# A change to a kernel

A Trainium2 kernel in raw Bass. Each change is traced through the code before it is run; then its result is given, and at the end why.

## The inputs

From the reference program:

~~~python
kernel_name = 'mk_flamingo_gated_d2_seqx_r8_be4e16'
~~~

The reference program's inputs, by name, type and shape:

~~~text
x: float32 [4, 512, 128]
ctx_1024: float32 [4, 77, 128]
mask_SxS2_ik0: int32 [512, 77]
g_xattn: float32 [2]
g_ffn: float32 [2]
L0_xattn_Wq: float32 [128, 128]
L0_xattn_Wkv: float32 [128, 256]
L0_xattn_Wo: float32 [128, 128]
L0_xattn_bo: float32 [128]
L0_ffn_Wr: float32 [128, 8]
L0_ffn_br: float32 [8]
L0_ffn_W1: float32 [8, 128, 256]
L0_ffn_b1: float32 [8, 256]
L0_ffn_W2: float32 [8, 256, 128]
L0_ffn_b2: float32 [8, 128]
L1_xattn_Wq: float32 [128, 128]
L1_xattn_bq: float32 [128]
L1_xattn_Wk: float32 [128, 128]
L1_xattn_bk: float32 [128]
L1_xattn_Wv: float32 [128, 128]
L1_xattn_bv: float32 [128]
L1_xattn_Wo: float32 [128, 128]
L1_xattn_bo: float32 [128]
L1_ffn_w_gate: float32 [8, 128]
L1_ffn_w_gate_proj: float32 [8, 256, 128]
L1_ffn_w_up_proj: float32 [8, 256, 128]
L1_ffn_w_down_proj: float32 [8, 128, 256]
~~~

## The kernel

This version passes the check below. Parts that the changes do not touch are left out, as marked.

~~~python
from contextlib import ExitStack
import concourse.bass as bass
from concourse import mybir
F32 = mybir.dt.float32
F32R = mybir.dt.float32r
BF16 = mybir.dt.bfloat16
I32 = mybir.dt.int32
ALU = mybir.AluOpType
ACT = mybir.ActivationFunctionType
AX = mybir.AxisListType
P = 128
D = 128
LAYERS = 2
NB, SEQ, KEYS = 4, 512, 77
TPB = SEQ // P
NT = NB * TPB
TOKENS = NB * SEQ
HEADS, HD = 16, 8
GROUPS, HPG = 4, 4
GK = HPG * KEYS
KT = 3
KROWS = 103
KSIZE = [min(KROWS, GK - KROWS * j) for j in range(KT)]
NS = KT * GROUPS
SCALE = float(HD) ** -0.5
EPS = 1e-5
E, HID = 8, 256
# ... lines 28 to 30 left out
SLOTS = 8
ROWS = 14
SHORT = 4
LAG_UP, LAG_DOWN, LAG_OUT = 1, 3, 4
CHOICES = [1, 2]
PARTS = 4
PART_NB = 2
PART_TOKENS = PART_NB * SEQ
TILES = [(PART_TOKENS * CHOICES[p // 2] + E * (P - 1)) // P for p in range(PARTS)]
FIRST = [sum(TILES[:p]) for p in range(PARTS)]
REGION = PART_TOKENS + P
# ... lines 42 to 48 stand in the diff
NOROW = 1 << 20
C_ID, C_COS, C_SIN = 0, P, P + SEQ
C_HM = C_SIN + SEQ
C_HMV = C_HM + HPG
C_U = C_HMV + KT * 32
C_DESC = C_U + P
C_EB = C_DESC + E
C_K128 = C_EB + E
C_LT = C_K128 + EXPERT_BLOCKS
C_J = C_LT + E * E
C_END = C_J + max(TILES)
# ... lines 60 to 63 left out
W_BQ = W_BR + E
W_BK = W_BQ + 1
W_END = W_BK + 1
SCORE_BANKS, RING = 2, 3
AUG_KEY = 32
AT = {
    "gather": 0, "results": 0, "stats": -26, "normalise": -25, "bias": 9, "maxima": -12, "turn": -22, "project": -20, "high": -19, "low": -19,
    "split": -3, "augment": -2, "weigh0": 5, "weigh1": 9, "weigh2": 13, "sums": 13, "den": 15, "widen": 15, "rden": 17,
# ... lines 72 to 77 stand in the diff
}
LAST = NS * (NB - 1)
SECOND = 95
RETURNED_FRONT = [
# ... lines 82 to 88 stand in the diff
UNITS_ALONE = [2] * 8
FRONT = {"stats", "normalise", "turn", "project", "high", "low"}
SECOND_FRONT = 6
TILE_AT = [51, 70, SECOND + 51, SECOND + 77]
WEIGHTS_AHEAD, ROWS_AHEAD = 5, 7
RETURN_AT = TILE_AT[2] + TILES[2] + LAG_OUT + 4
END = TILE_AT[3] + TILES[3] + LAG_OUT
STEPS = range(AT["stats"], END + 2 * NB + 1)
KEYS_AT = [-21, LAST + 12]
KEYS_SPREAD_AT = [-18, LAST + 14]
VALUES_AT = [[-2, -1, 0], [LAST + 26, LAST + 28, LAST + 30]]
BLOCKS_BY_ACT_AT = [-17, LAST + 25]
BLOCKS_BY_DVE_AT = [-17, LAST + 27]
SET_UP_AT = -14
MASK_AT = -5
def at_step(n, stage):
    l, b = divmod(n, NB)
    if l and stage in RETURNED_FRONT[b]:
# ... lines 107 to 112 stand in the diff
def score_tiles(k):
    return [(NB * l + (k - SECOND * l) // NS, (k - SECOND * l) % NS) for l in range(LAYERS) if 0 <= k - SECOND * l < NB * NS]
def max_units(k):
    found = []
    for n in range(LAYERS * NB):
        units = UNITS_ALONE if n == NB else UNITS
        i = k - at_step(n, "maxima")
        if 0 <= i < len(units):
            found += [(n, sum(units[:i]) + u) for u in range(units[i])]
    return found
def part_of(n):
    return n // PART_NB
def plans(k):
    return [p for p in range(PARTS) if at_step(PART_NB * p + PART_NB - 1, "plan") == k]
def tile_steps(k):
    return [(p, k - TILE_AT[p]) for p in range(PARTS) if 0 <= k - TILE_AT[p] <= TILES[p] - 1 + LAG_OUT]
def layer_of(j):
    return int(j >= FIRST[2])
def bcast(ap, axis, n):
    ap = ap.unsqueeze(axis)
    shape = list(ap.shape)
    shape[axis] = n
    return ap.broadcast_to(shape)
def two_layers(nc, x_in, ctx_in, ctxk_in, mask_in, gates_in, w0_in, w1_in, f0_in, f1_in, const_in, aug_in, ids_in, pad_in, out):
    w_in, f_in = [w0_in, w1_in], [f0_in, f1_in]
    with ExitStack() as ctx:
        def sb(name, shape, dt=F32):
            return ctx.enter_context(nc.sbuf_tensor(name, shape, dt))
        def pb(name):
# ... lines 142 to 148 stand in the diff
        ident = cst[:, C_ID:C_ID + P]
        cos, sin = cst[:, C_COS:C_COS + SEQ], cst[:, C_SIN:C_SIN + SEQ]
        hm = cst[:, C_HM:C_HM + HPG]
        hmv = cst[:, C_HMV:C_HMV + KT * 32].rearrange("p (j c) -> p j c", j=KT)
        desc, ebase = cst[:, C_DESC:C_DESC + E], cst[:, C_EB:C_EB + E]
        probs = sb("probs", [P, NS, SEQ])
        fw = sb("fw", [P, SLOTS, max(FW)])
        spare = probs[:, :, :].rearrange("p s c -> p (s c)")
# ... lines 157 to 159 left out
        pad = sb("pad", [P, PAY])
# ... lines 161 to 197 left out
        mv2 = sb("mv2", [P, TPB, 2])
        ve2 = sb("ve2", [P, TPB])
        rstd2 = sb("rstd2", [P, TPB])
        pay = [sb(f"pay{c}", [P, 2 * TPB, PAY]) for c in range(2)]
        nT2 = sb("nT2", [P, SEQ])
        lg = sb("lg", [P, TPB, E])
        lg2 = sb("lg2", [P, TPB, E])
        wt = sb("wt", [P, TPB, E])
        wm = sb("wm", [P, TPB])
# ... lines 207 to 212 stand in the diff
        expd = sb("expd", [P, TPB, E])
        se = sb("se", [P, TPB])
        re = sb("re", [P, TPB])
        rk = sb("rk", [P, TPB, E])
        ginv = sb("ginv", [P, TPB])
        slotf = sb("slotf", [P, TPB])
        slot = [sb(f"slot{c}", [P, NT], I32) for c in range(2)]
        gt = sb("gt", [P, E, EXPERT_BLOCKS])
        tiles = sb("tiles", [P, E])
        cumx = sb("cumx", [P, E, E])
        cum = sb("cum", [P, E])
        le = sb("le", [P, max(TILES), E])
        let = sb("let", [P, max(TILES), E])
        ej = sb("ej", [P, max(TILES)])
        kj = sb("kj", [P, max(TILES)])
        bj = sb("bj", [P, max(TILES)])
        meta = [sb(f"meta{p}", [1, 2, TILES[p]], I32) for p in range(PARTS)]
        pad_row = sb("pad_row", [1, E])
        pad_at = [sb(f"pad_at{p}", [1, E], I32) for p in range(PARTS)]
        xt = sb("xt", [P, ROWS, PAY])
# ... lines 233 to 243 left out
        zeros = xt[:, 0, 0:D]
        up_bank = ps_s
        turn_bank = [ps_n, ps_d]
        vtmp = [yin[0], [probs[:, NS // 2 + j, :] for j in range(KT)]]
# ... lines 248 to 256 left out
        padded, filled, s_zero = [None, None, sem("padded2"), sem("padded3")], [sem(f"filled{p}") for p in range(PARTS // 2)], sem("s_zero")
# ... lines 258 to 272 left out
        var2, rstd2_ok, nrm2_ok, pay_tr, nT2_ok = sem("var2"), sem("rstd2_ok"), sem("nrm2_ok"), sem("pay_tr"), sem("nT2_ok")
        pay2_ok = sem("pay2_ok")
        sh_ok, ex_ok, ohs_ok, slot_ok, scattered = sem("sh_ok"), sem("ex_ok"), sem("ohs_ok"), sem("slot_ok"), [sem(f"scattered{n}") for n in range(LAYERS * NB)]
        meta_ok = sem("meta_ok")
        s_dve, s_act, s_pool = sem("s_dve"), sem("s_act"), sem("s_pool")
        w_ld, r_ld = [sem(f"w_ld{i}") for i in range(SLOTS)], [sem(f"r_ld{i}") for i in range(ROWS)]
        f_bank, f_xT, f_up, f_hid = sem("f_bank"), sem("f_xT"), sem("f_up"), sem("f_hid")
        f_th, f_silu, f_y = sem("f_th"), sem("f_silu"), sem("f_y")
        f_put = [sem(f"f_put{i}") for i in range(ROWS)]
        y_ld = [[[sem(f"y_ld{l}_{b}_{c}") for c in range(CHOICES[l])] for b in range(NB)] for l in range(LAYERS)]
        x_ok, o_put = sem("x_ok"), sem("o_put")
# ... lines 284 to 289 stand in the diff
            def __init__(self, n=0):
                self.n = n
            def next(self):
                self.n += 1
                return self.n - 1
        def turn_step(p, t):
            return sum(TILES[q] + LAG_DOWN for q in range(p)) + t
# ... lines 297 to 303 left out
        def last_tiles(p):
            return range(FIRST[p] + TILES[p] - ROWS, FIRST[p] + TILES[p])
        def weights_of(j):
            return fw[:, j % SLOTS, :]
        def rows_of(j):
            return xt[:, j % ROWS, :]
        def return_at(b):
            return RETURN_AT + 3 * b if b < PART_NB else END + b
        @block.sync
        def _(sp):
# ... lines 314 to 327 left out
            def spread_q(n):
                if n >= 3:
                    sp.wait_ge(sc_full, NS * (n - 2))
# ... lines 331 to 337 left out
            def dummy_rows():
                sp.wait_ge(ld_pad, 16)
                for p in range(PARTS // 2, PARTS):
                    sp.dma_start(routed[p][DUMMY * P:(DUMMY + 1) * P, :], pad[:, :]).then_inc(padded[p], 16)
            def pad_rows(p):
                sp.wait_ge(pad_ok, p - PARTS // 2 + 1)
                _, offsets = nc.values_load_multi_w_load_instructions(
                    pad_at[p][0:1, :], engines=(mybir.EngineType.SP,), min_val=0, max_val=(DUMMY - 1) * P * PAY,
                    skip_runtime_bounds_check_because="no expert has more rows than a part has tokens")
                for e in range(E):
                    at = offsets[e]
                    sp.dma_start(routed[p].rearrange("k c -> (k c)")[bass.ds(at, P * PAY)].rearrange("(p c) -> p c", p=P), pad[:, :]).then_inc(padded[p], 16)
            weights_at, rows_from = [{}, {}, {}, {}], [{}, {}, {}, {}]
            def offsets(p, row, t, count, last):
                _, values = nc.values_load_multi_w_load_instructions(
                    meta[p][0:1, row, t:t + count], engines=(mybir.EngineType.SP,), min_val=0, max_val=last,
                    skip_runtime_bounds_check_because="plan clamps it")
                return {t + i: v for i, v in enumerate(values)}
            def load_weights(p, t):
                l, j = p // 2, FIRST[p] + t
                if t == 0:
                    sp.wait_ge(meta_ok, p + 1)
                    if p == 0:
                        for q in range(PARTS // 2):
                            sp.wait_ge(filled[q], 16)
                if t % SLOTS == 0:
                    weights_at[p].update(offsets(p, 0, t, min(SLOTS, TILES[p] - t), (E - 1) * P * FW[l]))
                if j >= SLOTS:
                    sp.wait_ge(f_y, j - SLOTS + 1)
# ... lines 367 to 374 stand in the diff
                    if p // 2:
                        sp.wait_ge(padded[p], 16 * (E + 1))
                if j >= ROWS:
# ... lines 378 to 384 stand in the diff
                sp.wait_ge(f_y, j + 1)
                sp.dma_start(tile_rows(p, t), rows_of(j)[:, 0:D]).then_inc(r_ld[j % ROWS], 16)
            def load_results(b):
                p = part_of(NB + b)
                if b % PART_NB == 0:
                    for j in last_tiles(p):
                        sp.wait_ge(*returned(j))
                    sp.wait_ge(pv_ok, KT * NB * LAYERS)
                for c in range(CHOICES[1]):
                    src = expert_out[c * TOKENS + b * SEQ:c * TOKENS + (b + 1) * SEQ, :].rearrange("(t p) d -> p t d", p=P)
                    if not c:
                        sp.wait_ge(x_ok, b + 1)
                    sp.dma_start(yin[c][b].rearrange("p (t c) -> p t c", c=D), src).then_inc(y_ld[1][b][c], 16)
# ... lines 398 to 400 left out
            for k in STEPS:
# ... lines 402 to 407 left out
                    if k == return_at(b) + 5:
                        store(b)
                for p in range(PARTS):
                    planned = at_step(PART_NB * p + PART_NB - 1, "plan")
                    if p < 2 and LAG_OUT <= k - TILE_AT[p] < TILES[p] + LAG_OUT:
                        keep_tile(p, k - TILE_AT[p] - LAG_OUT)
                    for t in range(TILES[p]):
# ... lines 415 to 421 stand in the diff
                    if n == 1:
                        sp.dma_start(w[1][:, :], w_in[1]).then_inc(ld_w[1], 16)
                        dummy_rows()
            sp.wait_ge(o_put, 16 * NB)
        @block.gpsimd
        def _(pool):
            chain = Count()
            def link(ins):
                ins.then_inc(s_pool, 1)
                pool.wait_ge(s_pool, chain.next() + 1)
# ... lines 432 to 436 left out
            for p in range(PARTS):
                last = nc.gpsimd.memset(run[p][:, 0, :], 0.0)
            last.then_inc(s_const, 1)
            def power(var, ve_, rstd_, done, n):
                pool.wait_ge(var, n + 1)
                link(nc.gpsimd.tensor_scalar(ve_[:, :], (mv if var is var1 else mv2)[:, :, 1], EPS, None, ALU.add))
                nc.gpsimd.tensor_tensor(rstd_[:, :], ve_[:, :], half[:, :], ALU.pow).then_inc(done, 1)
            def add_q(n):
# ... lines 445 to 447 left out
                nc.gpsimd.tensor_tensor(qr1[:, :], qr1[:, :], qr2[:, :], ALU.add).then_inc(q_ok, 1)
            def add_bias(n):
                l, b = divmod(n, NB)
                pool.wait_ge(s_tgbo, l + 1)
                pool.wait_ge(nrm_ok, n + 1)
                xb = x[:, b * TPB:(b + 1) * TPB, :]
                nc.gpsimd.tensor_tensor(xb, xb, bcast(tgbo[l][:, :], 1, TPB), ALU.add).then_inc(xb_ok, 1)
# ... lines 455 to 461 stand in the diff
                        pool.wait_ge(pay2_ok, n - NB + 1)
                for c in range(CHOICES[l]):
# ... lines 464 to 475 stand in the diff
            def put_tile(p, t):
                j = FIRST[p] + t
                pool.wait_ge(f_y, j + 1)
                pool.indirect_dma_start(
                    out=expert_out, out_offset=bass.IndirectOffsetOnAxis(ap=rows_of(j)[:, D:D + 1].bitcast(I32), axis=0),
                    in_=rows_of(j)[:, 0:D], in_offset=None, bounds_check=last_row, oob_is_err=False).then_inc(f_put[j % ROWS], 16)
            def gather(b):
                p = part_of(b)
                if b % PART_NB == 0:
# ... lines 485 to 488 left out
                for i in range(TPB):
                    t = b * TPB + i
                    pool.indirect_dma_start(
                        out=yin[0][b][:, i * D:(i + 1) * D], out_offset=None,
                        in_=routed[p], in_offset=bass.IndirectOffsetOnAxis(ap=slot[0][:, t:t + 1], axis=0)).then_inc(y_ld[0][b][0], 16)
            for k in STEPS:
                for n in due("project", k):
                    if n < NB:
                        add_q(n)
                for n in due("stats", k):
                    power(var1, ve, rstd, rstd1_ok, n)
                    if n == 0:
                        nc.gpsimd.memset(zeros, 0.0).then_inc(s_zero, 1)
                for n in due("bias", k):
                    add_bias(n)
                for n in due("stats2", k):
                    power(var2, ve2, rstd2, rstd2_ok, n)
# ... lines 506 to 508 left out
                for i in range(TPB):
                    for n in due(f"scatter{i}", k):
                        scatter(n, i)
                for n in due("gather", k):
                    if n >= NB:
                        gather(n - NB)
# ... lines 515 to 518 left out
        def _(act):
# ... lines 520 to 524 left out
            for c in range(2):
                nc.scalar.activation(select[:, c, :, 2 * c:2 * c + 2, :], bcast(ident.rearrange("p (g r) -> p g r", g=GROUPS), 2, 2), ACT.Copy).then_inc(s_select, 1)
# ... lines 527 to 535 left out
            def copy_augT(n):
                act.wait_ge(augt_tr, n + 1)
                if n >= 2:
                    act.wait_ge(sc_full, NS * (n - 1))
                nc.scalar.activation(augT[n % 2][:, :], ps_t[:, :], ACT.Copy).then_inc(augT_ok, 1)
            def exps(n, s):
                j, g = score_tile(s)
                act.wait_ge(sc_full, NS * n + s + 1)
                if n and g == 0:
                    act.wait_ge(pv_ok, KT * (n - 1) + j + 1)
                nc.scalar.activation(probs[0:KSIZE[j], s, :], ps_s[(NS * n + s) % SCORE_BANKS][0:KSIZE[j], :], ACT.Exp, scale=SCALE).then_inc(exp_ok, 1)
# ... lines 547 to 552 left out
            def widen_rd(n):
# ... lines 554 to 556 left out
                nc.scalar.activation(rdx[:, :].rearrange("p (q d) -> p q d", d=HD),
                                     bcast(rd[:, :, :].rearrange("p t h -> p (t h)"), 2, HD), ACT.Copy).then_inc(rdx_ok, 1)
            def copy_nT2(n):
                act.wait_ge(pay_tr, n + 1)
                nc.scalar.activation(nT2[:, :], ps_t[:, :], ACT.Copy).then_inc(nT2_ok, 1)
            def route_exp(n):
# ... lines 563 to 565 left out
                else:
                    nc.scalar.activation(se[:, :], shifted[:, :, 0], ACT.Exp).then_inc(ex_ok, 1)
# ... lines 568 to 571 left out
            def mask_keys(l):
                act.wait_ge(k_even, 2)
                act.wait_ge(k_odd, 2 + GROUPS * l)
                if l:
                    act.wait_ge(sc_full, NS * NB * l)
# ... lines 577 to 580 left out
            def relu(j):
                act.wait_ge(f_up, j + 1)
                for c in range(HC):
                    last = nc.scalar.activation(hid[j % 2][:, c, :], up_bank[j % 2][:, c * P:(c + 1) * P], ACT.Relu,
                                                bias=weights_of(j)[:, FW[0] - HC + c:FW[0] - HC + c + 1])
# ... lines 586 to 588 left out
                nc.scalar.activation(tanhs[j % 2], up_bank[j % 2][:, 0:HID], ACT.Tanh, scale=0.5).then_inc(f_th, 1)
            def read_turned(p, t):
                j, d = FIRST[p] + t, FIRST[p] + t - LAG_DOWN
                bank = turn_bank[t % 2]
                act.wait_ge(f_bank, turn_step(p, t) + 1)
                if t < TILES[p]:
                    nc.scalar.activation(xT[j % 2][:, :], bank[:, 0:P], ACT.Copy).then_inc(f_xT, 1)
                if t >= LAG_DOWN:
# ... lines 597 to 603 stand in the diff
                for p in range(PARTS // 2):
                    if k == FILL_AT[p]:
                        fill_rows(p)
                if k == MASK_AT:
                    act.wait_ge(mask_tr, 1)
                    nc.scalar.activation(maskT[:, :], ps_t[:, :], ACT.Copy).then_inc(maskT_ok, 1)
                for n in due("turn", k):
                    copy_nT(n)
                for n in due("high", k):
# ... lines 613 to 631 left out
                for p, t in tile_steps(k):
                    if p >= 2 and t < TILES[p] + LAG_DOWN:
                        read_turned(p, t)
                    if LAG_UP <= t < TILES[p] + LAG_UP:
                        (tanh if p >= 2 else relu)(FIRST[p] + t - LAG_UP)
        @block.tensor
        def _(pe):
# ... lines 639 to 661 left out
            def values(l, j):
# ... lines 663 to 667 left out
                for b in range(NB):
                    src = cx4[:, b, :, :].rearrange("p h k -> p (h k)")[:, KROWS * j:KROWS * j + KSIZE[j]]
                    last = nc.tensor.matmul(bank[0:KSIZE[j], b * D:(b + 1) * D], src, w[l][:, W_V:W_V + D], start=True, stop=True)
                last.then_inc(ring_full, 1)
            def transposes(src, done, read, value):
                if reader:
                    pe.wait_ge(*reader[-1])
                reader.append((read, value))
                for i in range(TPB):
                    last = nc.tensor.transpose(ps_t[:, i * P:(i + 1) * P], src(i), ident)
                last.then_inc(done, 1)
            def project(n):
# ... lines 680 to 701 left out
            def scores(n, s):
                l, b = divmod(n, NB)
                j, g = score_tile(s)
                k = NS * n + s
# ... lines 706 to 715 left out
            def weigh(n, j):
                l, b = divmod(n, NB)
                pe.wait_ge(exp_ok, NS * n + GROUPS * (j + 1))
# ... lines 719 to 734 left out
            def rden_to_dims(n):
                pe.wait_ge(rdx_ok, n + 1)
                transposes(lambda i: rdx[:, i * P:(i + 1) * P], rd_tr, att_ok, n + 1)
            def output(n):
                pe.wait_ge(att_ok, n + 1)
                bank = ring()
                for i in range(TPB):
                    last = nc.tensor.matmul(bank[:, i * D:(i + 1) * D], att[:, i * P:(i + 1) * P], w[n // NB][:, W_O:W_O + D], start=True, stop=True)
# ... lines 743 to 749 stand in the diff
                for i in range(TPB):
                    last = nc.tensor.matmul(bank[:, i * E:(i + 1) * E], nT2[:, i * P:(i + 1) * P], w[n // NB][:, W_R:W_R + E], start=True, stop=True)
                last.then_inc(ring_full, 1)
            def ranks(n):
                l, b = divmod(n, NB)
                pe.wait_ge(ohs_ok, n + 1)
                if n == 0:
                    pe.wait_ge(s_const, 1)
                bank = ring()
                nc.tensor.matmul(bank[:, 0:TPB * E], prefix16[:, :], ohs[:, :, :].rearrange("p t e -> p (t e)"), start=True, stop=False)
                for i in range(1, TPB):
                    nc.tensor.matmul(bank[:, i * E:TPB * E], ones16[:, :], ohs[:, 0:TPB - i, :].rearrange("p t e -> p (t e)"), start=False, stop=False)
                if n % PART_NB:
                    pe.wait_ge(run_ok, n)
                nc.tensor.matmul(bank[:, 0:TPB * E], ones16[:, :], bcast(run[part_of(n)][:, n % PART_NB, :], 1, TPB), start=False, stop=True).then_inc(ring_full, 1)
            def totals(p):
                pe.wait_ge(run_ok, PART_NB * (p + 1))
                nc.tensor.matmul(ring()[:, 0:E], ones16[:, :], run[p][:, PART_NB, :], start=True, stop=True).then_inc(ring_full, 1)
            def turn_and_down(p, t):
                l, j, d = p // 2, FIRST[p] + t, FIRST[p] + t - LAG_DOWN
                bank = turn_bank[t % 2]
                if t == 0 and p % 2 == 0:
                    pe.wait_ge(exp_ok, NS * NB * (l + 1))
# ... lines 773 to 776 left out
                if t < TILES[p]:
# ... lines 778 to 787 left out
            def up(p, j):
                pe.wait_ge(f_xT, j + 1)
                pe.wait_ge(w_ld[j % SLOTS], 16 * (j // SLOTS + 1))
# ... lines 791 to 794 left out
            for k in STEPS:
# ... lines 796 to 805 left out
                for n in due("ranks", k):
                    ranks(n)
                for p in plans(k):
                    totals(p)
                for n in due("project", k):
                    project(n)
# ... lines 812 to 824 left out
                for n in due("turn", k):
# ... lines 826 to 833 left out
                for p, t in tile_steps(k):
                    if t < TILES[p] + LAG_DOWN:
                        turn_and_down(p, t)
                    if LAG_UP <= t < TILES[p] + LAG_UP:
                        up(p, FIRST[p] + t - LAG_UP)
        @block.vector
        def _(dve):
            unit, chain = Count(), Count()
            def link(ins):
                ins.then_inc(s_dve, 1)
                dve.wait_ge(s_dve, chain.next() + 1)
# ... lines 845 to 848 left out
            def keys(l):
# ... lines 850 to 852 left out
                if l == 0:
                    nc.vector.tensor_tensor(kr1[:, :].rearrange(shape, b=NB), a.rearrange(shape, b=NB), bcast(cos[:, 0:KEYS], 1, NB),
                                            ALU.mult).then_inc(ring_used, 1)
                    a = ring()[:, 0:NB * KEYS]
                    nc.vector.tensor_tensor(kr2[:, :].rearrange(shape, b=NB), a.rearrange(shape, b=NB), bcast(sin[:, 0:KEYS], 1, NB),
                                            ALU.mult).then_inc(ring_used, 1)
                    dve.wait_ge(ring_used, unit.n)
                    link(nc.vector.tensor_tensor(kr1[:, :], kr1[:, :], kr2[:, :], ALU.add))
                else:
                    nc.vector.tensor_scalar(kr1[:, :], a, wl[:, W_BK:W_BK + 1], None, ALU.add).then_inc(ring_used, 1)
# ... lines 863 to 865 left out
                link(nc.vector.tensor_copy(khl[0][:, :], kr1[:, :]))
                link(nc.vector.tensor_tensor(khl[1][:, :], kr1[:, :], khl[0][:, :].bitcast(F32), ALU.subtract))
                dve.sem_inc(k_split, 1)
            def values(l, j):
                kk = KSIZE[j]
                if j == 0:
                    dve.wait_ge(ld_w[l], 16)
                    nc.vector.tensor_scalar(tgbo[l][:, :], w[l][:, W_BO:W_BO + D], tg[:, 2 * l:2 * l + 1], None, ALU.mult).then_inc(s_tgbo, 1)
# ... lines 874 to 877 left out
                link(nc.vector.tensor_tensor(vtmp[l][j][0:kk, :].rearrange("p (b c) -> p b c", b=NB), a[0:kk, :].rearrange("p (b c) -> p b c", b=NB),
                                             bcast(w[l][0:kk, W_BV:W_BV + D], 1, NB), ALU.add))
                dve.sem_inc(ring_used, 1)
                nc.vector.tensor_tensor(dst, vtmp[l][j][0:kk, :].rearrange("p (q c) -> p q c", c=32), bcast(hmv[0:kk, j, :], 1, NB * GROUPS), ALU.mult).then_inc(s_vb, 1)
            def take_keys(l):
                if l:
                    dve.wait_ge(pv_ok, KT * NB * l)
                for g in range(GROUPS) if l else range(1, GROUPS, 2):
# ... lines 886 to 891 left out
                    if l:
                        dve.wait_ge(k_odd, 2 + g + 1)
                        dve.sem_inc(ring_used, 1)
            def mask_keys(l):
                dve.wait_ge(k_even, 2)
                dve.wait_ge(k_odd, 2 + GROUPS * l)
                if l:
                    dve.wait_ge(sc_full, NS * NB * l)
                for h in range(HPG // 2, HPG):
                    last = nc.vector.tensor_scalar(ks_by_head[:, :, h * KEYS:(h + 1) * KEYS], ksp.rearrange("p (q k) -> p q k", k=KEYS),
                                                   hm[:, h:h + 1], None, ALU.mult)
                last.then_inc(ks_ok, 1)
            def set_up():
# ... lines 905 to 908 left out
                nc.vector.tensor_scalar(augt[1][:, :, AUG_KEY:AUG_KEY + KEYS], maski[:, :, :], 0.0, MASKED, ALU.is_equal, ALU.mult).then_inc(s_masked, 1)
            def statistics(src, st_, mv_, done):
                for i in range(TPB):
                    last = nc.vector.bn_stats(st_[:, i, :], src[:, i, :])
                link(last)
# ... lines 914 to 916 left out
            def normalise(src, dst, mv_, rstd_, done):
                for i in range(TPB):
                    last = nc.vector.tensor_scalar(dst(i), src[:, i, :], mv_[:, i, 0:1], rstd_[:, i:i + 1], ALU.subtract, ALU.mult)
                last.then_inc(done, 1)
            def xs(n):
                b = n % NB
                return x[:, b * TPB:(b + 1) * TPB, :]
            def front_stats(n):
# ... lines 925 to 928 left out
                statistics(xs(n), st, mv, var1)
            def front_normalise(n):
# ... lines 931 to 934 left out
                normalise(xs(n), lambda i: nrm[:, i, :], mv, rstd, nrm_ok)
            def rotate(n):
# ... lines 937 to 940 left out
                if n < NB:
                    nc.vector.tensor_tensor(qr1[:, :], a[:, :], cos, ALU.mult).then_inc(ring_used, 1)
                    a = ring()
                    nc.vector.tensor_tensor(qr2[:, :], a[:, :], sin, ALU.mult).then_inc(ring_used, 1)
                    dve.wait_ge(ring_used, unit.n)
                    dve.sem_inc(rot_ok, 1)
                else:
                    nc.vector.tensor_scalar(qr1[:, :], a[:, :], wl[:, W_BQ:W_BQ + 1], None, ALU.add).then_inc(ring_used, 1)
                    dve.wait_ge(ring_used, unit.n)
                    dve.sem_inc(q_ok, 1)
            def low_q(n):
                dve.wait_ge(qh_ok, n + 1)
                dve.wait_ge(q_ok, n + 1)
                nc.vector.tensor_tensor(qhl[1][n % 2][:, :], qr1[:, :], qhl[0][n % 2][:, :].bitcast(F32), ALU.subtract).then_inc(ql_ok, 1)
            def maxima(n, u):
                g, i = divmod(u, TPB)
                a = ring()
                nc.vector.tensor_reduce(negm[:, i, g * HPG:(g + 1) * HPG], a[:, 0:GK].rearrange("p (h k) -> p h k", h=HPG),
                                        AX.X, ALU.max, negate=True).then_inc(ring_used, 1)
            def split_max(n):
                l = n // NB
                at = augt[l]
# ... lines 963 to 967 left out
                if l:
                    link(nc.vector.tensor_scalar(negm[:, :, :], negm[:, :, :], CLAMP, None, ALU.min))
                link(nc.vector.tensor_copy(negmh[:, :, :], negm[:, :, :]))
                nc.vector.tensor_copy(at[:, :, 0:HEADS], negmh[:, :, :].bitcast(F32))
                nc.vector.tensor_tensor(at[:, :, HEADS:2 * HEADS], negm[:, :, :], negmh[:, :, :].bitcast(F32), ALU.subtract).then_inc(augt_ok, 1)
            def recip_den(n):
# ... lines 974 to 976 left out
                link(nc.vector.tensor_scalar(rd[:, :, :], ps_t[:, :].rearrange("p (t h d) -> p t h d", t=TPB, d=HD)[:, :, :, 0], 1e-30, None, ALU.max))
                nc.vector.reciprocal(rd[:, :, :], rd[:, :, :]).then_inc(rd_ok, 1)
            def weigh_out(n):
                dve.wait_ge(rd_tr, n + 1)
                dve.wait_ge(nd_ok, 2 * n + 2)
                nc.vector.tensor_tensor(att[:, :], ps_t[:, :], nums[:, :], ALU.mult).then_inc(att_ok, 1)
            def residual(n):
                l = n // NB
                a = ring()
                dve.wait_ge(xb_ok, n + 1)
                nc.vector.scalar_tensor_tensor(xs(n).rearrange("p t c -> p (t c)"), a[:, :], tg[:, 2 * l:2 * l + 1],
                                               xs(n).rearrange("p t c -> p (t c)"), ALU.mult, ALU.add).then_inc(ring_used, 1)
                dve.wait_ge(ring_used, unit.n)
# ... lines 990 to 998 stand in the diff
                link(nc.vector.tensor_tensor(wt[:, :, :], wt[:, :, :], bcast(desc, 1, TPB), ALU.mult))
                link(nc.vector.tensor_reduce(wm[:, :], wt[:, :, :], AX.X, ALU.max))
                link(nc.vector.tensor_tensor(one_hot[:, :, :], wt[:, :, :], bcast(wm[:, :], 2, E), ALU.is_equal))
            def choose(n):
                l, b = divmod(n, NB)
                a = ring()
# ... lines 1005 to 1015 stand in the diff
                    nc.vector.tensor_tensor(shifted[:, :, 0], mx[1][:, :], mx[0][:, :], ALU.subtract).then_inc(sh_ok, 1)
                    link(nc.vector.tensor_tensor(ohs[:, :, :], oh[0][:, :, :], oh[1][:, :, :], ALU.add))
                    src = ohs
                dve.sem_inc(ohs_ok, 1)
                link(nc.vector.tensor_reduce(tally[:, :], src[:, :, :].rearrange("p t e -> p e t"), AX.X, ALU.add))
                now = run[part_of(n)]
                nc.vector.tensor_tensor(now[:, n % PART_NB + 1, :], now[:, n % PART_NB, :], tally[:, :], ALU.add).then_inc(run_ok, 1)
            def label(n):
                l, b = divmod(n, NB)
                if n == NB:
                    dve.wait_ge(ld_i, 16)
                for c in range(CHOICES[l]):
                    nc.vector.tensor_copy(pay[c][:, pay_rows(n), D].bitcast(I32), ids[:, c, b * TPB:(b + 1) * TPB])
            def gate_and_slots(n):
                l, b = divmod(n, NB)
                now = slice(b * TPB, (b + 1) * TPB)
# ... lines 1032 to 1058 stand in the diff
                if l:
                    link(nc.vector.tensor_tensor(pad_row[:, :], a[0:1, 0:E], ebase[0:1, :], ALU.add))
                    nc.vector.tensor_scalar(pad_at[p][:, :], pad_row[:, :], float(PAY), None, ALU.mult).then_inc(pad_ok, 1)
                link(nc.vector.tensor_tensor(gt[:, :, :], bcast(a[:, 0:E], 2, EXPERT_BLOCKS), bcast(cst[:, C_K128:C_K128 + EXPERT_BLOCKS], 1, E), ALU.is_gt))
                dve.sem_inc(ring_used, 1)
# ... lines 1064 to 1078 stand in the diff
                nc.vector.scalar_tensor_tensor(silu[j % 2], tanhs[j % 2], 1.0, bank[:, 0:HID], ALU.add, ALU.mult).then_inc(f_silu, 1)
                dve.wait_ge(f_silu, j - FIRST[2] + 1)
                nc.vector.tensor_tensor(hid[j % 2][:, :, :].rearrange("p c t -> p (c t)"), silu[j % 2], bank[:, HID:2 * HID], ALU.mult).then_inc(f_hid, 1)
            def read_turned(p, t):
                j, d = FIRST[p] + t, FIRST[p] + t - LAG_DOWN
                bank = turn_bank[t % 2]
                dve.wait_ge(f_bank, turn_step(p, t) + 1)
                if t < TILES[p]:
                    nc.vector.tensor_copy(xT[j % 2][:, :], bank[:, 0:P]).then_inc(f_xT, 1)
                if t >= LAG_DOWN:
                    nc.vector.tensor_tensor(rows_of(d)[:, 0:D], bank[:, P:P + D], weights_of(d)[:, 2 * HID:2 * HID + D], ALU.add).then_inc(f_y, 1)
            def add_results(l, b):
                if l == 0:
                    dve.wait_ge(y_ld[0][b][0], 16 * TPB)
                    for i in range(TPB):
                        t = b * TPB + i
                        last = nc.vector.scalar_tensor_tensor(x[:, t, :], yin[0][b][:, i * D:(i + 1) * D], gates0[:, t:t + 1], x[:, t, :], ALU.mult, ALU.add)
                    last.then_inc(x_ok, 1)
                    return
                dst = xs(b).rearrange("p t c -> p (t c)")
                for c in range(CHOICES[l]):
                    dve.wait_ge(y_ld[l][b][c], 16)
                    last = nc.vector.tensor_tensor(dst, dst, yin[c][b], ALU.add)
                    if c < CHOICES[l] - 1:
                        link(last)
                last.then_inc(x_ok, 1)
            for k in STEPS:
# ... lines 1106 to 1113 left out
                for n in due("ranks", k):
                    gate_and_slots(n)
                for p in plans(k):
                    plan(p)
                for n in due("project", k):
                    rotate(n)
                for n in due("low", k):
# ... lines 1121 to 1141 left out
                for n in due("stats2", k):
                    statistics(xs(n), st2, mv2, var2)
                for n in due("results", k):
# ... lines 1145 to 1147 left out
                for n in due("stats", k):
                    front_stats(n)
                for n in due("normalise", k):
# ... lines 1151 to 1155 left out
                for p, t in tile_steps(k):
                    if p < 2 and t < TILES[p] + LAG_DOWN:
                        read_turned(p, t)
                    if p >= 2 and LAG_UP <= t < TILES[p] + LAG_UP:
# ... lines 1160 to 1163 left out
def _constants():
    import numpy as np
    c = np.zeros((P, C_END), np.float32)
# ... lines 1167 to 1174 left out
    aug = np.zeros((P, GROUPS, GK), np.float32)
# ... lines 1176 to 1189 left out
    c[:, C_J:C_END] = np.arange(max(TILES))
    token = np.arange(P)[:, None] + P * np.arange(NT)[None, :]
    ids = np.stack([token, token + TOKENS], 1).astype(np.int32)
    pad = np.zeros((P, PAY), np.float32)
    pad[:, D] = np.full(P, NOROW, np.int32).view(np.float32)
    return c, aug.reshape(P, -1), ids, pad
def kernel(**a):
# ... lines 1197 to 1203 left out
    zero = np.zeros(D, np.float32)
# ... lines 1205 to 1211 left out
    w1 = attention(a["L1_xattn_Wq"], a["L1_xattn_Wk"], a["L1_xattn_Wv"], a["L1_xattn_Wo"], a["L1_xattn_bq"], a["L1_xattn_bk"],
                   a["L1_xattn_bv"], a["L1_xattn_bo"], a["L1_ffn_w_gate"].T, np.zeros(E, np.float32))
# ... lines 1214 to 1231 left out
    aps = {k: nc.dram_tensor(k, v.shape, mybir.dt.from_np(v.dtype), kind="ExternalInput").ap() for k, v in arrays.items()}
    out = nc.dram_tensor("out", (P, NT, D), F32, kind="ExternalOutput").ap()
    two_layers(nc, **aps, out=out)
    r = run_bass_kernel_spmd(nc, [arrays], core_ids=[0])
    got = r.results[0]["out"]
    return np.ascontiguousarray(got.transpose(1, 0, 2).reshape(NB, SEQ, D))
~~~

## The check

Each version is built for the chip and then run in the instruction-level simulator with its race detector on. The run must end, and the outputs must be finite and agree with the reference within bounds. A version can fail by a data race, a semaphore race, a deadlock, NaN or inf, wrong values, a read of memory that it has not written, or a refusal by the build. The simulator fills memory that was never written with NaN and refuses most reads of bytes that still belong to an earlier tile.

## Change 1, to the kernel above

~~~diff
--- before.py
+++ after.py
@@ -42,7 +42,7 @@
 BLOCKS = REGION // P
 EXPERT_BLOCKS = PART_TOKENS // P
 DUMMY = E * BLOCKS
-FILL_AT = [1, 14]
+FILL_AT = [1, 2]
 PAY = D + 2
 ROW = [D, PAY]
 FW = [2 * HID + D + HC, 3 * HID]
@@ -72,6 +72,7 @@
     "output": 18, "stats2": 19, "normalise2": 23, "turn2": 23, "router": 25, "route_exp": 26, "ranks": 28,
     "plan": 30, "scatter0": 29, "scatter1": 31, "scatter2": 34, "scatter3": 35,
 }
+PLANNED = {"ranks": 27, "plan": 28}
 TAIL = {
     "den": 14, "widen": 14, "rden": 15, "output": 16, "stats2": 17, "normalise2": 18, "turn2": 19, "router": 20, "route_exp": 21,
     "ranks": 22, "plan": 23, "scatter0": 23, "scatter1": 23, "scatter2": 24, "scatter3": 24,
@@ -82,7 +83,7 @@
     {"gather": 70, "results": 77, "stats": 77, "normalise": 78, "turn": 79, "project": 80, "high": 81, "low": 81, "maxima": 85,
      "split": 93, "augment": 93},
     {"gather": 73, "results": 82, "stats": 82, "normalise": 83, "turn": 85, "project": 87, "high": 88, "low": 88},
-    {"gather": 90, "results": 99, "stats": 99, "normalise": 100, "turn": 101, "project": 102, "high": 103, "low": 103},
+    {"gather": 90, "results": 99, "stats": 99, "normalise": 101, "turn": 102, "project": 103, "high": 104, "low": 104},
     {"gather": 93, "results": 104},
 ]
 UNITS = [1, 2, 2, 2, 1, 2, 2, 2, 1, 1]
@@ -107,6 +108,10 @@
         return RETURNED_FRONT[b][stage]
     if l == 0 and b == 1 and stage in FRONT:
         return SECOND_FRONT + AT[stage]
+    if l == 0 and stage.startswith("scatter"):
+        return at_step(b // PART_NB * PART_NB + PART_NB - 1, "plan") + 1 + 2 * (b % PART_NB) + int(stage[-1]) // 2
+    if n == PART_NB - 1 and stage in PLANNED:
+        return NS * b + PLANNED[stage]
     return SECOND * l + NS * b + (TAIL[stage] if b == NB - 1 and stage in TAIL else AT[stage])
 def due(stage, k):
     return [n for n in range(LAYERS * NB) if at_step(n, stage) == k]
@@ -142,7 +147,7 @@
             return ctx.enter_context(nc.psum_tensor(name, [P, 512], F32))
         def sem(name):
             return ctx.enter_context(nc.semaphore(name))
-        routed = [nc.dram_tensor(f"routed{p}", ((DUMMY + (1 if p // 2 else TILES[p])) * P, ROW[p // 2]), F32, kind="Internal").ap() for p in range(PARTS)]
+        routed = [nc.dram_tensor(f"routed{p}", ((DUMMY + 1 if p // 2 else TILES[p]) * P, ROW[p // 2]), F32, kind="Internal").ap() for p in range(PARTS)]
         expert_out = nc.dram_tensor("expert_out", (CHOICES[1] * TOKENS, D), F32, kind="Internal").ap()
         x = sb("x", [P, NT, D])
         cst = sb("cst", [P, C_END])
@@ -207,6 +212,11 @@
         mx = [sb(f"mx{i}", [P, TPB]) for i in range(2)]
         oh = [sb(f"oh{i}", [P, TPB, E], BF16) for i in range(2)]
         ohs = sb("ohs", [P, TPB, E], BF16)
+        chosen = sb("chosen", [P, PART_NB, TPB, E], BF16)
+        place = sb("place", [P, PART_NB, TPB])
+        first_row = sb("first_row", [P, E])
+        moved = sb("moved", [P, PART_NB * TPB, E])
+        offset = sb("offset", [P, PART_NB * TPB])
         run = [sb(f"run{p}", [P, PART_NB + 1, E], BF16) for p in range(PARTS)]
         tally = sb("tally", [P, E])
         shifted = sb("shifted", [P, TPB, E])
@@ -284,6 +294,8 @@
         block = ctx.enter_context(nc.Block())
         def pay_rows(n):
             return slice((n % 2) * TPB, (n % 2 + 1) * TPB)
+        def pay_of(n):
+            return pay[0 if n >= NB else part_of(n)]
         def score_tile(s):
             return s // GROUPS, s % GROUPS
         class Count:
@@ -367,8 +379,8 @@
                 sp.dma_start(weights_of(j)[:, 0:FW[l]], f_in[l].rearrange("e p f -> (e p f)")[bass.ds(weights_at[p][t], P * FW[l])].rearrange("(p f) -> p f", p=P)).then_inc(w_ld[j % SLOTS], 16)
             def load_rows(p, t):
                 j = FIRST[p] + t
-                if t % SLOTS == 0:
-                    rows_from[p].update(offsets(p, 1, t, min(SLOTS, TILES[p] - t), (DUMMY + (0 if p // 2 else TILES[p] - 1)) * P * ROW[p // 2]))
+                if p // 2 and t % SLOTS == 0:
+                    rows_from[p].update(offsets(p, 1, t, min(SLOTS, TILES[p] - t), DUMMY * P * PAY))
                 if t == 0:
                     for n in range(PART_NB * p, PART_NB * (p + 1)):
                         sp.wait_ge(scattered[n], 16 * TPB * CHOICES[p // 2])
@@ -378,7 +390,9 @@
                     sp.wait_ge(*returned(j - ROWS))
                 sp.dma_start(rows_of(j)[:, 0:ROW[p // 2]], tile_rows(p, t)).then_inc(r_ld[j % ROWS], 16)
             def tile_rows(p, t):
-                size = P * ROW[p // 2]
+                if p // 2 == 0:
+                    return routed[p][t * P:(t + 1) * P, :]
+                size = P * PAY
                 return routed[p].rearrange("k c -> (k c)")[bass.ds(rows_from[p][t], size)].rearrange("(p c) -> p c", p=P)
             def keep_tile(p, t):
                 j = FIRST[p] + t
@@ -415,7 +429,7 @@
                         if k == max(planned, TILE_AT[p] + t - WEIGHTS_AHEAD):
                             load_weights(p, t)
                     for t in range(TILES[p]):
-                        if k == TILE_AT[p] + max(-1, t - ROWS_AHEAD):
+                        if k == TILE_AT[p] + max(-5 if p % 2 else -1, t - ROWS_AHEAD):
                             load_rows(p, t)
                 for n in due("low", k):
                     spread_q(n)
@@ -455,7 +469,7 @@
             def scatter(n, i):
                 l, b = divmod(n, NB)
                 if i == 0:
-                    pool.wait_ge(slot_ok, n + 1)
+                    pool.wait_ge(slot_ok, PARTS // 2 + n - NB + 1 if l else part_of(n) + 1)
                     if l == 0:
                         pool.wait_ge(filled[part_of(n)], 16)
                     if l:
@@ -464,12 +478,11 @@
                     t = b * TPB + i
                     pool.indirect_dma_start(
                         out=routed[part_of(n)], out_offset=bass.IndirectOffsetOnAxis(ap=slot[c][:, t:t + 1], axis=0),
-                        in_=pay[c][:, (b % 2) * TPB + i, 0:ROW[l]], in_offset=None).then_inc(scattered[n], 16)
+                        in_=(pay[c] if l else pay_of(n))[:, (b % 2) * TPB + i, 0:ROW[l]], in_offset=None).then_inc(scattered[n], 16)
             def second_copy(n):
                 at = pay_rows(n)
                 pool.wait_ge(nrm2_ok, n + 1)
-                if n >= NB + 2:
-                    pool.wait_ge(scattered[n - 2], 16 * TPB * CHOICES[1])
+                pool.wait_ge(scattered[n - 2], 16 * TPB * CHOICES[(n - 2) // NB])
                 nc.gpsimd.tensor_copy(pay[1][:, at, 0:D], pay[0][:, at, 0:D]).then_inc(pay2_ok, 1)
             last_row = pool.alloc_register("last_row")
             pool.reg_mov(last_row, CHOICES[1] * TOKENS - 1)
@@ -597,7 +610,7 @@
                     nc.scalar.activation(rows_of(d)[:, 0:D], bank[:, P:P + D], ACT.Copy, scale=rows_of(d)[:, D + 1:D + 2]).then_inc(f_y, 1)
             def fill_rows(p):
                 act.wait_ge(s_zero, 1)
-                act.dma_start(routed[p].rearrange("(k p) c -> p k c", p=P), bcast(zeros, 1, DUMMY + TILES[p])).then_inc(filled[p], 16)
+                act.dma_start(routed[p].rearrange("(k p) c -> p k c", p=P), bcast(zeros, 1, TILES[p])).then_inc(filled[p], 16)
             for k in STEPS:
                 for n, s in score_tiles(k):
                     exps(n, s)
@@ -743,7 +756,7 @@
                 last.then_inc(ring_full, 1)
             def routed_T(n):
                 pe.wait_ge(nrm2_ok, n + 1)
-                transposes(lambda i: pay[0][:, (n % 2) * TPB + i, 0:D], pay_tr, nT2_ok, n + 1)
+                transposes(lambda i: pay_of(n)[:, (n % 2) * TPB + i, 0:D], pay_tr, nT2_ok, n + 1)
             def router(n):
                 pe.wait_ge(nT2_ok, n + 1)
                 bank = ring()
@@ -990,9 +1003,10 @@
             def normalise2(n):
                 dve.wait_ge(rstd2_ok, n + 1)
                 dve.wait_ge(var2, n + 1)
-                if n >= 2:
-                    dve.wait_ge(scattered[n - 2], 16 * TPB * CHOICES[(n - 2) // NB])
-                normalise(xs(n), lambda i: pay[0][:, (n % 2) * TPB + i, 0:D], mv2, rstd2, nrm2_ok)
+                if n >= NB:
+                    m = n - NB if n < NB + 2 else n - 2
+                    dve.wait_ge(scattered[m], 16 * TPB * CHOICES[m // NB])
+                normalise(xs(n), lambda i: pay_of(n)[:, (n % 2) * TPB + i, 0:D], mv2, rstd2, nrm2_ok)
             def best(src, m, one_hot):
                 link(nc.vector.tensor_reduce(m[:, :], src[:, :, :], AX.X, ALU.max))
                 link(nc.vector.tensor_tensor(wt[:, :, :], src[:, :, :], bcast(m[:, :], 2, E), ALU.is_equal))
@@ -1005,11 +1019,12 @@
                 link(nc.vector.tensor_tensor(lg[:, :, :], a[:, 0:TPB * E].rearrange("p (t e) -> p t e", t=TPB),
                                              bcast(w[l][:, W_BR:W_BR + E], 1, TPB), ALU.add))
                 dve.sem_inc(ring_used, 1)
-                best(lg, mx[0], oh[0])
+                first = oh[0] if l else chosen[:, b % PART_NB, :, :]
+                best(lg, mx[0], first)
                 if l == 0:
                     nc.vector.tensor_tensor(shifted[:, :, :], lg[:, :, :], bcast(mx[0][:, :], 2, E), ALU.subtract).then_inc(sh_ok, 1)
-                    link(nc.vector.tensor_copy(ohs[:, :, :], oh[0][:, :, :]))
-                    src = oh[0]
+                    link(nc.vector.tensor_copy(ohs[:, :, :], first))
+                    src = ohs
                 else:
                     link(nc.vector.scalar_tensor_tensor(lg2[:, :, :], oh[0][:, :, :], MASKED, lg[:, :, :], ALU.mult, ALU.add))
                     best(lg2, mx[1], oh[1])
@@ -1032,27 +1047,38 @@
                 scale = tg[:, 2 * l + 1:2 * l + 2]
                 gcol = [pay[c][:, pay_rows(n), D + 1] for c in range(2)] if l else [gates0[:, now]]
                 picked, row = (wt, lg2), (slotf, wm)
+                if l == 0:
+                    picked, row = (wt,), (place[:, b % PART_NB, :],)
                 dve.wait_ge(ex_ok, n + 1)
                 a = ring()
                 if l == 0:
                     nc.vector.tensor_reduce(se[:, :], expd[:, :, :], AX.X, ALU.add)
+                    link(nc.vector.tensor_copy(rk[:, :, :], a[:, 0:TPB * E].rearrange("p (t e) -> p t e", t=TPB)))
                 else:
                     nc.vector.tensor_scalar(re[:, :], se[:, :], 1.0, None, ALU.add)
-                link(nc.vector.tensor_tensor(rk[:, :, :], a[:, 0:TPB * E].rearrange("p (t e) -> p t e", t=TPB), bcast(ebase, 1, TPB), ALU.add))
+                    link(nc.vector.tensor_tensor(rk[:, :, :], a[:, 0:TPB * E].rearrange("p (t e) -> p t e", t=TPB), bcast(ebase, 1, TPB), ALU.add))
                 dve.sem_inc(ring_used, 1)
                 nc.vector.reciprocal(ginv[:, :], (re if l else se)[:, :])
                 for c in range(CHOICES[l]):
-                    last = nc.vector.tensor_tensor(picked[c][:, :, :], rk[:, :, :], oh[c][:, :, :], ALU.mult)
+                    last = nc.vector.tensor_tensor(picked[c][:, :, :], rk[:, :, :], oh[c][:, :, :] if l else chosen[:, b % PART_NB, :, :], ALU.mult)
                 link(last)
                 nc.vector.tensor_scalar(gcol[0], ginv[:, :], scale, 0.5 if l else 1.0, ALU.mult, ALU.mult)
                 for c in range(CHOICES[l]):
                     last = nc.vector.tensor_reduce(row[c][:, :], picked[c][:, :, :], AX.X, ALU.add)
                 link(last)
-                if l:
-                    nc.vector.tensor_tensor(gcol[1], gcol[0], se[:, :], ALU.mult)
+                if l == 0:
+                    return
+                nc.vector.tensor_tensor(gcol[1], gcol[0], se[:, :], ALU.mult)
                 for c in range(CHOICES[l]):
                     last = nc.vector.tensor_copy(slot[c][:, now], row[c][:, :])
                 last.then_inc(slot_ok, 1)
+            def close_ranks(p):
+                link(nc.vector.tensor_tensor(first_row[:, :], cum[:, :], tiles[:, :], ALU.subtract))
+                link(nc.vector.tensor_scalar(first_row[:, :], first_row[:, :], float(P), None, ALU.mult))
+                link(nc.vector.tensor_tensor(moved[:, :, :], chosen[:, :, :, :].rearrange("p b t e -> p (b t) e"), bcast(first_row[:, :], 1, PART_NB * TPB), ALU.mult))
+                link(nc.vector.tensor_reduce(offset[:, :], moved[:, :, :], AX.X, ALU.add))
+                at = slice(p * PART_NB * TPB, (p + 1) * PART_NB * TPB)
+                nc.vector.tensor_tensor(slot[0][:, at], offset[:, :], place[:, :, :].rearrange("p b t -> p (b t)"), ALU.add).then_inc(slot_ok, 1)
             def plan(p):
                 l, nt = p // 2, TILES[p]
                 a = ring()
@@ -1064,15 +1090,21 @@
                 link(nc.vector.tensor_reduce(tiles[:, :], gt[:, :, :], AX.X, ALU.add))
                 link(nc.vector.tensor_tensor(cumx[:, :, :], bcast(tiles[:, :], 1, E), cst[:, C_LT:C_LT + E * E].rearrange("p (e f) -> p e f", e=E), ALU.mult))
                 link(nc.vector.tensor_reduce(cum[:, :], cumx[:, :, :], AX.X, ALU.add))
+                if l == 0:
+                    close_ranks(p)
                 jj = cst[:, C_J:C_J + nt]
                 link(nc.vector.tensor_tensor(le[:, 0:nt, :], bcast(cum[:, :], 1, nt), bcast(jj, 2, E), ALU.is_le))
+                if l == 0:
+                    link(nc.vector.tensor_reduce(ej[:, 0:nt], le[:, 0:nt, :], AX.X, ALU.add))
+                    nc.vector.tensor_scalar(meta[p][0:1, 0, :], ej[0:1, 0:nt], float(E - 1), float(P * FW[l]), ALU.min, ALU.mult).then_inc(meta_ok, 1)
+                    return
                 nc.vector.tensor_tensor(let[:, 0:nt, :], le[:, 0:nt, :], bcast(tiles[:, :], 1, nt), ALU.mult)
                 link(nc.vector.tensor_reduce(ej[:, 0:nt], le[:, 0:nt, :], AX.X, ALU.add))
                 link(nc.vector.tensor_reduce(kj[:, 0:nt], let[:, 0:nt, :], AX.X, ALU.add))
                 link(nc.vector.tensor_tensor(kj[:, 0:nt], jj, kj[:, 0:nt], ALU.subtract))
                 link(nc.vector.scalar_tensor_tensor(bj[:, 0:nt], ej[:, 0:nt], float(BLOCKS), kj[:, 0:nt], ALU.mult, ALU.add))
                 nc.vector.tensor_scalar(meta[p][0:1, 0, :], ej[0:1, 0:nt], float(E - 1), float(P * FW[l]), ALU.min, ALU.mult)
-                nc.vector.tensor_scalar(meta[p][0:1, 1, :], bj[0:1, 0:nt], float(DUMMY + (0 if l else nt - 1)), float(P * ROW[l]), ALU.min, ALU.mult).then_inc(meta_ok, 1)
+                nc.vector.tensor_scalar(meta[p][0:1, 1, :], bj[0:1, 0:nt], float(DUMMY), float(P * PAY), ALU.min, ALU.mult).then_inc(meta_ok, 1)
             def hidden(j):
                 dve.wait_ge(f_th, j - FIRST[2] + 1)
                 bank = up_bank[j % 2]
~~~

### Trace

1. Hunks in order.
- `FILL_AT` moves the part 1 zero fill from step 14 to 2.
- `PLANNED` gives n=1 ranks 27 and plan 28.
- `RETURNED_FRONT[2]` moves normalise, turn, project, high and low of n=6 one step later.
- `at_step` puts layer 0 scatters after the part's plan.
- `routed[0..1]` shrink to `TILES[p]*P` rows.
- New SBUF tensors: `chosen`, `place`, `first_row`, `moved`, `offset`.
- `pay_of` picks `pay[0]` or `pay[1]`.
- `load_rows` and `tile_rows` use static addresses for p<2, and part 1 rows load from step 65.
- `scatter` uses new `slot_ok` values and `pay_of`. `second_copy` always waits.
- `fill_rows` covers `TILES[p]` blocks. `routed_T` and `normalise2` use `pay_of`, and the latter waits on different `scattered`.
- `choose` writes `chosen`, `gate_and_slots` writes `place`, `close_ranks` writes `slot[0]`, and `plan` shortens for l=0.

2. Sizes. `TILES[0]` = (1024 + 8·127)//128 = 2040//128 = 15, and layer 1 gives 23. The shape expression parses as `(DUMMY + 1) if p // 2 else TILES[p]`, so layer 0 has 1920 rows of 128 and layer 1 is as before. The fill's view is [128, 15, 128] on both sides. Does every expert layout fit in 15 blocks? Each expert takes ceil(c/128) ≤ (c+127)/128 and the counts sum to 1024, so at most 15 blocks. The largest slot is 1919, in bounds.

3. Slot arithmetic. `cum` is inclusive, because tile j's expert is the count of `cum <= j`. So `(cum - tiles) * P` is the first row of an expert. Is the rank zero-based, now that `ebase` is not added for l=0? The layer 1 line `pad_row = a + ebase` must name the first free row, so `ebase` carries no minus one and the prefix is strict. Rank plus first row is therefore dense and unique. `totals` multiplies by `ones16`, so every partition holds the same counts. Tile t of the static address then belongs to the expert that `meta` row 0 gives. Tail tiles hold zeros from the fill and are never gathered.

4. Shapes. `chosen` rearranged is [128,8,8], and `first_row` broadcast matches. `offset`, `place` flattened and `slot[0][:, at]` are all [128,8]. For p=1, `at` is 8:16, which equals b·TPB+i for b=2,3. Operands are SBUF bf16 or fp32, and the int32 output is exact at these sizes. The only PSUM operand added is the one in the `rk` copy, as before. Growth is 128+32+32+256+32 = 480 bytes per partition; the total cannot be formed from the printed lines.

5. VectorE read after write. The Trainium skill's VectorE page says the drain does not make a same-engine read safe. In `close_ranks`, `cum` and `tiles` were linked before the call, and `first_row` (twice), `moved` and `offset` are each linked. `place` is written by the reduce followed by `link(last)` before the return. `chosen` ends `best` with a link. `se` is reduced, then the `rk` copy is linked, so the later `reciprocal` reads a finished `se`. `ginv` precedes `link(last)` of the product. `ohs` is linked before `src = ohs` is reduced. `ej` is linked before `meta`. No unlinked dependency appears.

6. Reuse of `chosen` and `place`. Part 0: ranks(0) at 28, ranks(1) at 12+27=39, plan at 40. The next writers are choose(2), router stage at 49, and ranks(2) at 52, both on the same engine after many links. Part 1: ranks(2) 52, ranks(3) 36+22=58, plan 59. Layer 1 uses `oh` and never touches either buffer.

7. Scatter timing. n=0 falls at 41,41,42,42; n=1 at 43,43,44,44; n=2 at 60,60,61,61; n=3 at 62,62,63,63. `i == 0` comes first in each, so its waits cover the rest. `slot_ok` becomes 1 at step 40 and 2 at step 59, then one more per layer 1 batch. The waits are `part_of(n)+1` = 1,1,2,2 and, for n=4, 2+0+1 = 3; for n=7, 6. These counts agree.

8. Payload buffers. Layer 0 batches 0,1 use `pay[0]` rows 0-3 and 4-7, and batches 2,3 use `pay[1]`, so no layer 0 overwrite occurs and the removed wait is not owed. n=4 writes `pay[0]` rows 0-3: m=0, wait 64. n=5: m=1, 64. n=6: m=4, 128. n=7: m=5, 128. `second_copy(4)` overwrites `pay[1]` rows 0-3, last read by scatter 2: it waits `scattered[2]` ≥ 64. n=5 waits `scattered[3]`, n=6 waits `scattered[4]` ≥ 128. Could TensorE still be reading `pay[1]` for n=2? Scatter 2 followed `slot_ok`, which followed choose(2), which needed router(2), behind `nT2_ok` and `pay_tr`. Ordered. Layer 0 scatters read columns 0:128 only, so label's column D is clear of them.

9. `routed` accesses. The scatter waits on `filled[part_of(n)]`; `load_rows` at t=0 waits on both `scattered` at 64. `keep_tile` waits on `f_y`, which follows that tile's load, and writes the same 128 rows. `zeros` lies in xt row 0; SP waits on both `filled` at step 46, ahead of row loads at 50, and the earlier fill only widens the margin.

10. Early row loads for part 1. Step 65 issues t=0,1,2: j=15,16,17, each behind `returned(j-14)` for tiles 1,2,3, kept at steps 56,57,58. t=13 at step 76 needs tile 14, kept at 69. The keeps are earlier on SP, so no cycle forms. `scattered[3]` comes from Pool step 63, and Pool there depends on VectorE step 59 and on the early fill of part 1. Each `r_ld` sees its next load only after its keep has been met.

11. Schedule shifts. n=1 now has router 37, route_exp 38, ranks 39, plan 40, the spacing that `TAIL` has (20,21,22,23). `ring()` users follow `due` on both engines, ranks then plans then project in each, so the bank order moves together; the parts of the loops before and between are left out. For n=6: project 103, high 104, maxima 107; normalise at 101 reads `mv` and `rstd`, next rewritten at n=7's stats, step 105. `transposes` waits on the recorded reader, and that list is built in PE's own order.

12. Gather. For part 0 at step 70 it follows keeps ending at 51+14+4=69; `last_tiles` covers tiles 1 to 14, and tile 0 shares `r_ld[0]` with tile 14. Layer 1's overwrite of `slot[0]` comes after results of the gather have reached `x`.

13. Weighing. No fault is met in the printed lines. The riskiest new access is Pool's copy into `pay[1]` for n=4, whose rows layer 0 now scatters from; `pool.wait_ge(scattered[n - 2], ...)` closes it. The remaining doubt is ring order in the unseen loop lines and SBUF room. The forecast is that the version passes.

Verdict before the run: it passes the check (chance of passing: 84 in 100).

### Result

The version passed the check. It also gave the right result on a Trainium2 chip.

## Why change 1 passed

A near version failed with a semaphore race:

~~~text
SemaphoreRace: Pool (I-1274) waits for semaphore $182 slot_ok >= 1, which can be met by DVE (I-5179) (incremented it to 1) and also by DVE (I-5180) (incremented it to 2): on hardware the wait may pass after either.
~~~

From that version to this one:

~~~diff
--- before.py
+++ after.py
@@ -470,5 +470,5 @@
                 l, b = divmod(n, NB)
                 if i == 0:
-                    pool.wait_ge(slot_ok, n + 1)
+                    pool.wait_ge(slot_ok, PARTS // 2 + n - NB + 1 if l else part_of(n) + 1)
                     if l == 0:
                         pool.wait_ge(filled[part_of(n)], 16)
@@ -1080,5 +1080,4 @@
                 at = slice(p * PART_NB * TPB, (p + 1) * PART_NB * TPB)
                 nc.vector.tensor_tensor(slot[0][:, at], offset[:, :], place[:, :, :].rearrange("p b t -> p (b t)"), ALU.add).then_inc(slot_ok, 1)
-                dve.sem_inc(slot_ok, PART_NB - 1)
             def plan(p):
                 l, nt = p // 2, TILES[p]
~~~

The change moves layer 0's slots from one result per batch to one per part. The tightest place is therefore the handshake on `slot_ok`. `close_ranks` writes all eight columns `slot[0][:, at]` with one `tensor_tensor` that carries `.then_inc(slot_ok, 1)`. Pool waits for `part_of(n) + 1` in layer 0, so 1, 1, 2, 2. In layer 1 it waits for `PARTS // 2 + n - NB + 1`, so 3 to 6. Each value is reached by exactly one increment, attached to the instruction that writes the slots.

The near version kept `n + 1` and made up the count with `dve.sem_inc(slot_ok, PART_NB - 1)`. The value 1 for n=0 could then be met by the `tensor_tensor` or by the bare increment, which the message names as I-5179 and I-5180. Which instruction is which is likely, from their order in the code.

The message states the rule: on hardware the wait may pass after either. The Trainium skill's PSUM page gives the mechanism: a sequencer instruction waits only for dispatch of earlier work, so its increment is no completion signal, while an engine-attached one is. Its VectorE page counts a semaphore op among what the sequencer handles alone. The scatter could thus have read slots not yet written; the near version on a chip is not run.

The trace in hindsight. The forecast was right. Step 7 decided it: one increment per part, waits of 1, 1, 2, 2 and then 3 to 6. It matched the counts, but did not spell out that the increment sits on the instruction that writes the slots. Step 3 inferred zero-based ranks from `pad_row`, with the constants left out. Steps 10 to 12 lean on unprinted lines of `returned`, `gather` and the step loops, and step 4 could form no space total. The result settles that the build finds room, and that ring order and ranks gave right values in the simulator and in the chip run.

To carry over. When several per-batch semaphore increments are merged into one, renumber the waits so that each value is met by the increment on the writing instruction. Do not pad the count with a bare `sem_inc` that is not ordered after that increment, because a wait may pass on it before the write has completed.
